# A change to a kernel

A Trainium2 kernel in raw Bass. Each change is traced through the code before it is run; then its result is given, and at the end why.

## The inputs

From the reference program:

~~~python
kernel_name = 'mk_prb_d1_jaxref_r4_0f5a1b'
~~~

The reference program's inputs, by name, type and shape:

~~~text
L0_attn_x: float32 [4, 1024, 256]
L0_attn_Wd_q_w: float32 [256, 128]
L0_attn_Wd_q_b: float32 [128]
L0_attn_Wu_q_w: float32 [128, 256]
L0_attn_Wu_q_b: float32 [256]
L0_attn_Wq_r_w: float32 [128, 256]
L0_attn_Wq_r_b: float32 [256]
L0_attn_Wk_r_w: float32 [256, 256]
L0_attn_Wk_r_b: float32 [256]
L0_attn_Wd_kv_w: float32 [256, 128]
L0_attn_Wd_kv_b: float32 [128]
L0_attn_Wu_k_w: float32 [128, 256]
L0_attn_Wu_k_b: float32 [256]
L0_attn_Wu_v_w: float32 [128, 256]
L0_attn_Wu_v_b: float32 [256]
L0_attn_Wo_w: float32 [256, 256]
L0_attn_Wo_b: float32 [256]
L0_ffn_gate_w: float32 [8, 256]
L0_ffn_ln_gamma: float32 [256]
L0_ffn_ln_beta: float32 [256]
L0_ffn_fc1s: float32 [8, 1024, 256]
L0_ffn_b1s: float32 [8, 1024]
L0_ffn_fc2s: float32 [8, 256, 1024]
L0_ffn_b2s: float32 [8, 256]
~~~

## The kernel

This version passes the check below. Parts that the changes do not touch are left out, as marked.

~~~python
from contextlib import ExitStack
import numpy as np
import concourse.bass as bass
from concourse import mybir
F32 = mybir.dt.float32
BF16 = mybir.dt.bfloat16
I32 = mybir.dt.int32
U32 = mybir.dt.uint32
ALU = mybir.AluOpType
ACT = mybir.ActivationFunctionType
AX = mybir.AxisListType
P = 128
B, S, D = 4, 1024, 256
TOK = B * S
H, HD = 16, 16
LAT = 128
SCALE = float(np.float32(1.0) / np.sqrt(np.float32(H + LAT + LAT)))
E, FF = 8, 1024
KEEP = TOK // E
EPS = 1e-5
CH = 512
NCH = TOK // CH
TPC = CH // P
NT = TOK // P
KB = D // P
ROW = D + E
RUN = TOK // 16
G4 = 4
NG = H // G4
KT = S // P
QT = S // P
VW = HD + 1
ARENA = 18688
TERMS = 6
PAIR = HD // 2
KROWS = TERMS * HD
AUG = KROWS + 3
BISECT = 26
LO, HI = 32, 16
def rope_tables():
    pos = np.arange(S, dtype=np.float32)[:, None]
    ids = np.arange(D // 2, dtype=np.float32)
    theta = (np.float32(10000.0) ** (np.float32(-2.0) * ids)) / np.float32(D // 2)
    r = (pos * theta[None, :].astype(np.float32)).astype(np.float32)
    return np.cos(r).T.astype(np.float32), -np.sin(r).T.astype(np.float32), np.sin(r).T.astype(np.float32)
def constants():
    i = np.arange(P)
    same = i[:, None] // 16 == i[None, :] // 16
    parts = [np.eye(P), same, same & (i[:, None] < i[None, :]), np.tile(np.arange(LO), (P, 1)), i[:, None]]
    return np.ascontiguousarray(np.concatenate([p.astype(np.float32) for p in parts] + list(rope_tables()), 1))
class Chain:
    def __init__(self, eng, sem):
        self.eng, self.sem, self.base, self.k = eng, sem, 0, 0
    def start(self, base):
        self.base, self.k = base, 0
    def __call__(self, ins):
        ins.then_inc(self.sem, 1)
        self.k += 1
        self.eng.wait_ge(self.sem, self.base + self.k)
    def end(self, n):
        assert self.k == n, (self.k, n)
        return self.base + n
SLOTS = 3
SPARE = 4
def side_stream(g, first, last):
    early = []
    if not (first and g == 0):
        early += [("norm", 0), ("norm", 1)]
        if g == 0:
            early += [("turn", n) for n in range(4)] + [("out", n) for n in range(4)]
    nxt = [] if last and g == NG - 1 else [("max", n) for n in range(2 * G4 * QT)]
    lead = 4 if nxt else 0
    seq = nxt[:lead] + early + nxt[lead:] + ([("neg",)] if nxt else [])
    steps = G4 * KT
    out = [[[] for _ in range(SLOTS)] for _ in range(steps)]
    per = max(2.0, len(seq) / (steps - SPARE))
    at = 0
    for st in range(steps):
        take = min(len(seq), int(per * (st + 1) + 1e-6)) - at
        places = {0: [], 1: [2], 2: [1, 2], 3: [0, 1, 2]}[take]
        for p in places:
            out[st][p].append(seq[at])
            at += 1
    assert at == len(seq)
    return out
def uses(first, last):
    return [sum(len(p) for st in side_stream(g, first, last) for p in st) for g in range(NG)]
def program(nc, x, wdq, wdkv, wuq, wqr, wkr, wuk, wuv, wo, cols, buv, bo, gate, fc1, b1, fc2, b2, const,
            acc, table, qk, out):
    ctx = ExitStack()
    with ctx:
        def sb(name, shape, dt=F32):
            return ctx.enter_context(nc.sbuf_tensor(name, shape, dt))
        def sem(name):
            return ctx.enter_context(nc.semaphore(name))
        consts = sb("consts", [P, 3 * P + LO + 1 + 3 * S])
        ident, same, before = (consts[:, n * P:(n + 1) * P] for n in range(3))
# ... lines 98 to 114 left out
        V = sb("V", [P, NT, H, VW])
        Vg = sb("Vg", [P, 2, KT, G4, VW])
        marks = sb("marks", [P, RUN])
        idx = sb("idx", [P, E, 4], U32)
        scores = sb("scores", [P, RUN])
# ... lines 120 to 135 left out
        fc2_s = [flat[:, n * 4096 + 2048:(n + 1) * 4096].rearrange("p (k d) -> p k d", k=FF // P) for n in range(2)]
# ... lines 137 to 141 left out
        at = [0]
        def view(n, dt=F32):
            a = arena[:, at[0]:at[0] + n]
            at[0] += n
            assert at[0] <= ARENA, at[0]
            return a if dt == F32 else a.bitcast(dt)
# ... lines 148 to 153 left out
        at[0] = after_xnT
# ... lines 155 to 158 left out
        at[0] = 0
# ... lines 160 to 171 left out
        wtok = view(RUN).rearrange("p (t e) -> p t e", t=NT)
        tok = view(E * 2 * HI).rearrange("p (e w l) -> p e w l", e=E, w=2)
        idx32 = view(E * HI, U32).rearrange("p (e l) -> p e l", e=E)
        at[0] = 0
        hT = view(FF // P * KEEP).rearrange("p (f s) -> p f s", f=FF // P)
# ... lines 177 to 179 left out
        res = view(2 * 4 * D).rearrange("p (c s d) -> p c s d", c=2, s=4)
        b2_s = view(2 * D).rearrange("p (c d) -> p c d", c=2)
        b1_s = view(2 * FF // P).rearrange("p (c f) -> p c f", c=2)
        hmax = view(2 * G4 * QT)
        nmax = view(G4 * QT)
        rsum = view(2 * 16).rearrange("p (c t h) -> p c t h", c=2, t=4)
        nrest = view(P)[0:G4 * QT, :]
        nparts = view(3 * P // 2, BF16)[0:G4 * QT, :].rearrange("p (r q) -> p r q", r=3)
        assert at[0] <= ARENA - 2 * 4096, at[0]
        at[0] = 0
        accb = view(QT * D).rearrange("p (t d) -> p t d", t=QT)
        outs = view(QT * D).rearrange("p (t d) -> p t d", t=QT)
        O = view(QT * D).rearrange("p (t d) -> p t d", t=QT)
        OT = view(KB * S).rearrange("p (k t) -> p k t", k=KB)
        pvs = view(S)
        qkb = [qkbuf[:, n, :, :, :] for n in range(2)]
        qkb += [arena[:, ARENA - (2 - n) * 4096:ARENA - (1 - n) * 4096].bitcast(BF16).rearrange("p (o h s) -> p o h s", o=2, h=G4)
                for n in range(2)]
        PS = ctx.enter_context(nc.psum_tensor("PS", [P, 8, 512], F32))
        names = """w_in x_in0 x_in1 mv_done rstd_done xn_done rows_done base_done xnT_ready xnT_done lg_ready lg_done
            acc_out0 acc_out1 tab_out0 tab_out1 s_in tanh_done
            cnt_ready cnt_sum ct_ready ct_done kr_ready qr_ready qc_ready kc_ready v_ready kr_done qr_done qc_done
            kc_done v_done added cast1 cast2 resid parts_done qk_out0 qk_out1 parts_free res_free
            sum_ready sums_done pos_ready pos_done oh_done hi_done tok_ready tok_done idx_in wcol_ready wcol_done wcol_out
            fc_in0 fc_in1 got_in0 got_in1 wsel_done yT_ready yT_done hT_ready hT_done o_ready o_done o_out0 o_out1
            qk_in0 qk_in1 qk_in2 qk_in3 aug_in ones_rows_done side_ready side_done nmax_done sc_ready exp_done pv_ready pv_done
            vg_done accb_in accb_done out_out ones_done dve_chain pool_chain""".split()
        s = {n: sem(n) for n in names}
        block = ctx.enter_context(nc.Block())
        LEAD = 2 * G4 * QT + 1
        U_FIRST, U_MID = sum(uses(True, False)), sum(uses(False, False))
        def side_base(b):
            if isinstance(b, int):
                return LEAD if b == 0 else LEAD + U_FIRST + (b - 1) * U_MID
            return b * U_MID + (LEAD + U_FIRST - U_MID)
        assert LEAD % 2 == 1 and U_FIRST % 2 == 0 and U_MID % 2 == 0
        def flat_stream(g, first, last):
            return [u for st in side_stream(g, first, last) for p in st for u in p]
        def before_group(g, first):
            return sum(uses(first, False)[:g])
        EARLY = 10
        TAIL = side_base(B - 1) + sum(uses(False, True))
        tail_uses = [("norm", 0), ("norm", 1)] + [("turn", n) for n in range(4)] + [("out", n) for n in range(4)]
        @block.sync
        def _(sp):
# ... lines 225 to 254 left out
            def load_expert(e, cc):
                sem_in = s[f"fc_in{cc}"]
                one = bass.ds(e, 1)
                sp.dma_start(fc1_s[cc], fc1[one, :, :].rearrange("e (k p) f -> p (e k) f", p=P)).then_inc(sem_in, 16)
                sp.dma_start(fc2_s[cc], fc2[one, :, :].rearrange("e (k p) d -> p (e k) d", p=P)).then_inc(sem_in, 16)
            def load_biases(e, cc):
                sem_in = s[f"fc_in{cc}"]
                one = bass.ds(e, 1)
                sp.dma_start(b1_s[:, cc, :], b1[one, :, :].rearrange("e p f -> (e p) f")).then_inc(sem_in, 16)
                sp.dma_start(b2_s[:, cc, :], b2[one, :].rearrange("e d -> (e d)").partition_broadcast(P)).then_inc(sem_in, 16)
# ... lines 265 to 274 left out
                                sp.dma_start(dst, parts[:, cc, o, r, eo, :]).then_inc(s[f"qk_out{cc}"], 16)
                    sp.wait_ge(s[f"qk_out{cc}"], b * 192 + 192)
                    sp.sem_inc(s["parts_free"], 1)
            sp.wait_ge(s["wcol_done"], 1)
            with nc.allow_non_contiguous_dma(reason="eight scores of a token"):
                sp.dma_start(table[:, D:ROW].rearrange("(t p) e -> p t e", p=P), wtok).then_inc(s["wcol_out"], 16)
            sp.wait_ge(s["tok_done"], 1)
            for q in range(4):
                sp.dma_start(idx[LO * q:LO * (q + 1), :, :], idx32[0:LO, :, 4 * q:4 * q + 4]).then_inc(s["idx_in"], 16)
            def load_qk(b, g):
                sem_in = s[f"qk_in{g}"]
                for eo in range(2):
                    row = eo * KROWS // 2
                    for n0, n in ((0, 3), (3, 2), (5, 1)):
                        src = qk[0, bass.ds(b, 1), eo, g * G4:(g + 1) * G4, 0:n, :, :].rearrange("b h r j t -> (b r j) h t")
                        lo = row + n0 * PAIR
                        sp.dma_start(qkb[g][lo:lo + n * PAIR, 0, :, :], src).then_inc(sem_in, 16)
                    for n, part in enumerate((0, 0, 0, 1, 1, 2)):
                        src = qk[1, bass.ds(b, 1), eo, g * G4:(g + 1) * G4, part, :, :].rearrange("b h j t -> (b j) h t")
                        lo = row + n * PAIR
                        sp.dma_start(qkb[g][lo:lo + PAIR, 1, :, :], src).then_inc(sem_in, 16)
            for c in range(2):
                sp.wait_ge(s[f"qk_out{c}"], 192 * (NCH // 2))
            sp.wait_ge(s["parts_done"], 2 * NCH + 4)
            sp.wait_ge(s["idx_in"], 64)
            load_biases(0, 0)
            load_biases(1, 1)
            for g in range(NG):
                load_qk(0, g)
            with sp.Fori(0, E // 2 - 1) as h:
                for cc in range(2):
# ... lines 306 to 309 left out
            def load_aug(g, count):
                sp.wait_ge(s["side_done"], count)
                for part in range(3):
                    sp.dma_start(qkb[g][KROWS + part:KROWS + part + 1, 0, :, :].rearrange("p h (t q) -> p (h t) q", q=P),
                                 nparts[:, part, :]).then_inc(s["aug_in"], 16)
            load_aug(0, LEAD)
            def attend_row(b, first, last):
                for g in range(NG):
                    if g == 0 and not first:
                        sp.dma_start(accb, acc[bass.ds((b - 1) * S, S), :].rearrange("(t p) d -> p t d", p=P)).then_inc(s["accb_in"], 16)
                    if g == 2 and not first:
                        sp.wait_ge(s["side_done"], side_base(b) + before_group(1, first))
                        sp.dma_start(out[bass.ds((b - 1) * S, S), :].rearrange("(t p) d -> p t d", p=P), outs).then_inc(s["out_out"], 16)
                    if not (last and g == NG - 1):
                        load_aug((g + 1) % NG, side_base(b) + before_group(g + 1, first))
                    if g == 3 and not first:
                        sp.wait_ge(s["out_out"], b * 16)
                    if not last:
                        sp.wait_ge(s["sc_ready"], (b * NG + g + 1) * (G4 * KT))
                        load_qk(b + 1, g)
# ... lines 330 to 352 left out
            def rsqrt(cc, which):
                chain(nc.gpsimd.tensor_tensor(out=ve[:, cc, which, :], in0=mv[:, cc, which, :, 1], in1=eps[:, :], op=ALU.add))
                nc.gpsimd.tensor_tensor(out=rstd[:, cc, which, :], in0=ve[:, cc, which, :], in1=minus_half[:, :],
                                        op=ALU.pow).then_inc(s["rstd_done"], 1)
# ... lines 357 to 389 left out
            def gather(e):
                cc = e % 2
                if e >= 2:
                    pool.wait_ge(s["yT_ready"], e - 1)
                    pool.wait_ge(s["wsel_done"], e - 1)
                for sl in range(4):
                    nc.gpsimd.indirect_dma_start(got[:, cc, sl, :], None, table,
                                                 bass.IndirectOffsetOnAxis(ap=idx[:, e, sl:sl + 1], axis=0)).then_inc(s[f"got_in{cc}"], 16)
# ... lines 398 to 420 left out
            def add_bias(b):
                pool.wait_ge(s["accb_in"], b * 16)
                nc.gpsimd.tensor_tensor(out=accb, in0=accb, in1=b_o[:, :].unsqueeze(1).broadcast_to([P, QT, D]),
                                        op=ALU.add).then_inc(s["accb_done"], 1)
            def values_row(b, first):
                for g in range(NG):
                    if not (first and g < 2):
                        pool.wait_ge(s["pv_ready"], (b * NG + g - 1) * KT)
                    nc.gpsimd.tensor_copy(Vg[:, g % 2, :, :, :], V[:, bass.ds(b * KT, KT), g * G4:(g + 1) * G4, :]).then_inc(s["vg_done"], 1)
                    if g == 0 and not first:
                        add_bias(b)
# ... lines 432 to 437 left out
        def _(act):
            act.sem_inc(s["xnT_done"], 2)
            act.sem_inc(s["lg_done"], 2)
            with act.Fori(0, NCH // 2) as b:
                for cc in range(2):
                    c = b * 2 + cc
                    act.wait_ge(s["xnT_ready"], c + 3)
                    nc.scalar.activation(xnT[:, :, bass.ds(c * CH, CH)], PS[:, 2 * cc:2 * cc + 2, :], ACT.Copy).then_inc(s["xnT_done"], 1)
                    act.wait_ge(s["lg_ready"], c + 1)
                    nc.scalar.activation(logits[:, bass.ds(c * CH, CH)], PS[0:E, 4 + cc, :], ACT.Copy).then_inc(s["lg_done"], 1)
            act.wait_ge(s["s_in"], 16)
            nc.scalar.activation(scores[:, :], scores[:, :], ACT.Tanh).then_inc(s["tanh_done"], 1)
            for c in range(2):
                act.wait_ge(s[f"tab_out{c}"], 16 * (NCH // 2))
                act.wait_ge(s[f"acc_out{c}"], 16 * (NCH // 2))
            with act.Fori(0, NCH // 2) as b:
                for cc in range(2):
                    c = b * 2 + cc
                    act.wait_ge(s["ct_ready"], c + 1)
                    act.wait_ge(s["v_ready"], c + 1)
                    nc.scalar.activation(ctq, PS[:, 0, :], ACT.Identity, bias=b_dq)
                    nc.scalar.activation(ctkv, PS[:, 1, :], ACT.Identity, bias=b_dkv).then_inc(s["ct_done"], 1)
                    act.wait_ge(s["parts_free"], c + 1)
                    for o in range(2):
                        act.wait_ge(s["added"], c * 2 + o + 1)
                        nc.scalar.activation(parts[:, cc, o, 0, :, :], full[:, cc, o, :, :], ACT.Copy).then_inc(s["cast1"], 1)
                    for o in range(2):
                        act.wait_ge(s["resid"], c * 2 + o + 1)
                        nc.scalar.activation(parts[:, cc, o, 1, :, :], full[:, cc, o, :, :], ACT.Copy).then_inc(s["cast2"], 1)
            with act.Fori(0, E // 2) as h:
                for cc in range(2):
                    e = h * 2 + cc
                    act.wait_ge(s[f"fc_in{cc}"], h * 64 + 64)
                    for f in range(FF // P):
                        act.wait_ge(s["hT_ready"], e * 8 + f + 1)
                        if f == 0:
                            act.wait_ge(s["o_ready"], e + 1)
                        nc.scalar.activation(hT[:, f, :], PS[:, 2 + f % 2, :], ACT.Gelu_apprx_tanh,
                                             bias=b1_s[:, cc, f:f + 1]).then_inc(s["hT_done"], 1)
            def attend_row(b, first, last):
                for g in range(NG):
                    n = b * NG + g
                    for st in range(G4 * KT):
                        kt, j = divmod(st, G4)
                        act.wait_ge(s["sc_ready"], n * (G4 * KT) + st + 1)
                        if not (first and g == 0 and kt < 2):
                            act.wait_ge(s["pv_ready"], n * KT + kt - 1)
                        nc.scalar.activation(expP[:, kt % 2, j, :], PS[:, 2 * (st % 2):2 * (st % 2) + 2, :],
                                             ACT.Exp, scale=SCALE).then_inc(s["exp_done"], 1)
                    act.wait_ge(s["pv_ready"], n * KT + KT)
                    if not (first and g == 0):
                        at_norm = flat_stream(g, first, last).index(("norm", 1)) + 1
                        act.wait_ge(s["side_ready"], side_base(b) + before_group(g, first) + at_norm)
                    nc.scalar.activation(pvs, PS[:, 4:6, :], ACT.Copy).then_inc(s["pv_done"], 1)
            for c in range(2):
                act.wait_ge(s[f"o_out{c}"], 64 * E // 2)
            attend_row(0, True, False)
            with act.Fori(1, B - 1) as b:
                attend_row(b, False, False)
            attend_row(B - 1, False, True)
        @block.vector
        def _(dve):
            chain = Chain(dve, s["dve_chain"])
            dve.sem_inc(s["kc_done"], 1)
            dve.sem_inc(s["v_done"], 1)
            dve.sem_inc(s["o_done"], 1)
# ... lines 504 to 507 left out
            NORM = 2
            def stats(src, cc, which):
                for t in range(TPC):
                    last = nc.vector.bn_stats(stat[:, which, t, :], src[:, cc, t, :])
                chain(last)
                nc.vector.memset(held[:, :], 0.0)
                for t in range(TPC):
                    last = nc.vector.bn_aggr(mv[:, cc, which, t, :], stat[:, which, t, :])
                last.then_inc(s["mv_done"], 1)
# ... lines 517 to 543 left out
            def probe_start():
                chain(nc.vector.tensor_tensor(out=cand[:, :], in0=thr[:, :], in1=step[:, :], op=ALU.add))
                nc.vector.tensor_scalar(marks[:, :], scores[:, :], cand[:, :], None, ALU.is_ge, ALU.add,
                                        accum_out=cnt[:, :]).then_inc(s["cnt_ready"], 1)
            def probe_end(n):
                dve.wait_ge(s["cnt_sum"], n)
                chain(nc.vector.tensor_scalar(cand[:, :], PS[:, 7, 0:1], float(KEEP), step[:, :], ALU.is_ge, ALU.mult))
                nc.vector.tensor_tensor(out=thr[:, :], in0=thr[:, :], in1=cand[:, :], op=ALU.add)
                chain(nc.vector.tensor_scalar(step[:, :], step[:, :], 0.5, None, ALU.mult))
            PROBE = 3
# ... lines 554 to 579 left out
                    def combine(o, banks, bias):
                        for eo in range(2):
                            last = nc.vector.scalar_tensor_tensor(out=full[:, cc, o, eo, :], in0=PS[:, banks[eo], :], scalar=bias[eo],
                                                                  in1=tu[:, cc, o, 0, eo, :], op0=ALU.add, op1=ALU.add)
                        return last
# ... lines 585 to 651 left out
            with dve.Fori(0, E // 2) as h:
                for cc in range(2):
# ... lines 654 to 656 left out
                    for k in range(KB):
                        last = nc.vector.tensor_scalar(yT[:, k, :], PS[:, k, :], gamma[k], beta[k], ALU.mult, ALU.add)
                    last.then_inc(s["yT_done"], 1)
                    dve.wait_ge(s[f"fc_in{cc}"], h * 64 + 64)
                    dve.wait_ge(s["wsel_done"], e + 1)
                    dve.wait_ge(s["res_free"], e + 1)
                    dve.wait_ge(s["o_ready"], e + 2)
                    chain(nc.vector.tensor_tensor(out=res[:, cc, :, :], in0=PS[:, 4:8, 0:D],
                                                  in1=b2_s[:, cc, :].unsqueeze(1).broadcast_to([P, 4, D]), op=ALU.add))
                    for sl in range(4):
                        last = nc.vector.tensor_scalar(res[:, cc, sl, :], res[:, cc, sl, :], wsel[:, cc, sl:sl + 1], None, ALU.mult)
# ... lines 668 to 670 left out
            for g in range(NG):
                last = nc.vector.memset(qkb[g][KROWS:AUG, 1, :, :], 1.0)
            last.then_inc(s["ones_rows_done"], 1)
            def run_side(seq, count, parity, g, row):
                for k, u in enumerate(seq):
                    bank = 6 + (parity + k) % 2
                    dve.wait_ge(s["side_ready"], count + k + 1)
                    if u[0] == "max":
                        nc.vector.tensor_reduce(hmax[:, u[1]:u[1] + 1], PS[:, bank, :], AX.X, ALU.max).then_inc(s["side_done"], 1)
                        if u[1] == 2 * G4 * QT - 1:
                            dve.wait_ge(s["side_done"], count + k + 1)
                            nc.vector.tensor_reduce(nmax, hmax.rearrange("p (t k) -> p t k", k=2), AX.X, ALU.max,
                                                    negate=True).then_inc(s["nmax_done"], 1)
                    elif u[0] == "neg":
                        m = PS[0:G4 * QT, bank, 0:P]
                        chain(nc.vector.tensor_copy(nparts[:, 0, :], m))
                        chain(nc.vector.tensor_tensor(out=nrest, in0=m, in1=nparts[:, 0, :], op=ALU.subtract))
                        chain(nc.vector.tensor_copy(nparts[:, 1, :], nrest))
                        nc.vector.tensor_tensor(out=nparts[:, 2, :], in0=nrest, in1=nparts[:, 1, :], op=ALU.subtract).then_inc(s["side_done"], 1)
                    elif u[0] == "norm":
                        half, pg = u[1], (g - 1) % NG
                        o4 = PS[:, bank, :].rearrange("p (t h d) -> p t h d", t=4, h=G4)
                        dst = O[:, half * 4:half * 4 + 4, pg * G4 * HD:(pg + 1) * G4 * HD].rearrange("p t (h d) -> p t h d", h=G4)
                        chain(nc.vector.reciprocal(rsum[:, half, :, :], o4[:, :, :, HD]))
                        nc.vector.tensor_tensor(out=dst, in0=o4[:, :, :, 0:HD], in1=rsum[:, half, :, :].unsqueeze(3).broadcast_to([P, 4, G4, HD]),
                                                op=ALU.mult).then_inc(s["side_done"], 1)
                    elif u[0] == "turn":
                        kb, half = divmod(u[1], 2)
                        nc.vector.tensor_copy(OT[:, kb, half * 512:(half + 1) * 512], PS[:, bank, :]).then_inc(s["side_done"], 1)
                    else:
                        if u[1] == 0:
                            dve.wait_ge(s["accb_done"], row)
                        i = u[1]
                        nc.vector.tensor_tensor(out=outs[:, 2 * i:2 * i + 2, :], in0=PS[:, bank, :].rearrange("p (t d) -> p t d", t=2),
                                                in1=accb[:, 2 * i:2 * i + 2, :], op=ALU.add).then_inc(s["side_done"], 1)
            lead_uses = [("max", n) for n in range(2 * G4 * QT)] + [("neg",)]
            chain.start(done)
            run_side(lead_uses, 0, 0, 0, None)
            done = chain.end(3)
            for c in range(2):
                dve.wait_ge(s[f"o_out{c}"], 64 * E // 2)
            def chained(first, last):
                kinds = [u[0] for g in range(NG) for u in flat_stream(g, first, last)]
                return 3 * kinds.count("neg") + kinds.count("norm")
            C_FIRST, C_MID, C_LAST = chained(True, False), chained(False, False), chained(False, True)
            def attend_row(b, first, last):
                chain.start(done if first else b * C_MID + (done + C_FIRST - C_MID))
                for g in range(NG):
                    ahead = before_group(g, first)
                    run_side(flat_stream(g, first, last), side_base(b) + ahead, 1 + ahead, g, b)
                chain.end(chained(first, last))
            attend_row(0, True, False)
# ... lines 723 to 728 left out
        def _(pe):
# ... lines 730 to 748 left out
            def count(n):
                pe.wait_ge(s["cnt_ready"], n)
                mm(PS[:, 7, 0:1], same, cnt[:, :], start=True, stop=True).then_inc(s["cnt_sum"], 1)
# ... lines 752 to 758 left out
                    def xT(k):
                        return xnT[:, k, bass.ds(c * CH, CH)]
                    def single(bank, w, src):
                        return mm(PS[:, bank, :], w, src, start=True, stop=True)
# ... lines 763 to 809 left out
            with pe.Fori(0, E // 2) as h:
                for cc in range(2):
# ... lines 812 to 824 left out
                        for k in range(KB):
                            last = mm(PS[:, 2 + f % 2, :], fc1_s[cc][:, k, f * P:(f + 1) * P], yT[:, k, :], start=k == 0, stop=k == KB - 1)
                        last.then_inc(s["hT_ready"], 1)
                    pe.wait_ge(s["o_done"], e + 1)
                    for sl in range(4):
                        for f in range(FF // P):
                            if sl == 0:
                                pe.wait_ge(s["hT_done"], e * 8 + f + 1)
                            last = mm(PS[:, 4 + sl, 0:D], hT[:, f, sl * P:(sl + 1) * P], fc2_s[cc][:, f, :], start=f == 0, stop=f == FF // P - 1)
                    last.then_inc(s["o_ready"], 1)
            def side_use(u, count, parity, g, n):
                bank = 6 + parity % 2
                if not (isinstance(count, int) and count < 2):
                    pe.wait_ge(s["side_done"], count - 1)
                if u[0] == "max":
                    q, k = (qkb[(g + 1) % NG][0:KROWS, o, :, :] for o in range(2))
                    j, rest = divmod(u[1], 2 * QT)
                    qt, half = divmod(rest, 2)
                    ins = mm(PS[:, bank, :], q[:, j, qt * P:(qt + 1) * P], k[:, j, half * 512:(half + 1) * 512], start=True, stop=True)
                elif u[0] == "neg":
                    pe.wait_ge(s["nmax_done"], n + 2)
                    ins = nc.tensor.transpose(PS[0:G4 * QT, bank, 0:P], nmax, ident)
                elif u[0] == "norm":
                    if u[1] == 0:
                        pe.wait_ge(s["pv_done"], n)
                    for t in range(4):
                        q0 = (u[1] * 4 + t) * P
                        ins = nc.tensor.transpose(PS[:, bank, t * P:(t + 1) * P], pvs[:, q0:q0 + P], ident)
                elif u[0] == "turn":
                    if u[1] == 0:
                        pe.wait_ge(s["side_done"], count)
                    kb, half = divmod(u[1], 2)
                    for t in range(4):
                        ins = nc.tensor.transpose(PS[:, bank, t * P:(t + 1) * P], O[:, half * 4 + t, kb * P:(kb + 1) * P], ident)
                else:
                    if u[1] == 0:
                        pe.wait_ge(s["side_done"], count)
                    for t in range(2):
                        q0 = (u[1] * 2 + t) * P
                        for kb in range(KB):
                            ins = mm(PS[:, bank, t * D:(t + 1) * D], OT[:, kb, q0:q0 + P], w_o[:, kb, :], start=kb == 0, stop=kb == KB - 1)
                ins.then_inc(s["side_ready"], 1)
            pe.wait_ge(s["qk_in0"], 18 * 16)
            pe.wait_ge(s["o_done"], E + 1)
            pe.wait_ge(s["ones_rows_done"], 1)
            for n, u in enumerate([("max", n) for n in range(2 * G4 * QT)] + [("neg",)]):
                side_use(u, n, n, NG - 1, -1)
            def values(g, n, kt, quarter, first):
                if quarter == 0:
                    pe.wait_ge(s["exp_done"], n * (G4 * KT) + (kt + 1) * G4)
                    if kt == 0:
                        pe.wait_ge(s["vg_done"], n + 1)
                        if not (first and g == 0):
                            pe.wait_ge(s["pv_done"], n)
                half, q0 = quarter // 2, quarter % 2 * 256
                for j in range(G4):
                    ins = mm(PS[LO * j:LO * j + VW, 4 + half, q0:q0 + 256], Vg[:, g % 2, kt, j, :], expP[:, kt % 2, j, quarter * 256:(quarter + 1) * 256],
                             start=kt == 0 and q0 == 0, stop=kt == KT - 1, skip_group_check=True)
                if quarter == 3:
                    ins.then_inc(s["pv_ready"], 1)
            def attend_row(b, first, last):
                for g in range(NG):
                    n = b * NG + g
                    k = before_group(g, first)
                    pe.wait_ge(s["aug_in"], n * 48 + 48)
                    if not (last and g == NG - 1):
                        pe.wait_ge(s[f"qk_in{(g + 1) % NG}"], (b + (g + 1) // NG) * 288 + 288)
                    for st, places in enumerate(side_stream(g, first, last)):
                        kt, j = divmod(st, G4)
                        for place, todo in enumerate(places):
                            if place == 1:
                                if not (first and g == 0 and st < 2):
                                    pe.wait_ge(s["exp_done"], n * (G4 * KT) + st - 1)
                                for half in range(2):
                                    ins = mm(PS[:, 2 * (st % 2) + half, :], qkb[g][0:AUG, 1, j, kt * P:(kt + 1) * P],
                                             qkb[g][0:AUG, 0, j, half * 512:(half + 1) * 512], start=True, stop=True)
                                ins.then_inc(s["sc_ready"], 1)
                            if place == 2 and kt > 0:
                                values(g, n, kt - 1, j, first)
                            for u in todo:
                                side_use(u, side_base(b) + k, 1 + k, g, n)
                                k += 1
                    for quarter in range(4):
                        values(g, n, KT - 1, quarter, first)
            attend_row(0, True, False)
            with pe.Fori(1, B - 1) as b:
                attend_row(b, False, False)
            attend_row(B - 1, False, True)
            for k, u in enumerate(tail_uses):
                side_use(u, TAIL + k, TAIL + k, 0, B * NG)
def kernel(**inputs):
    import concourse.bacc as bacc
    from concourse.bass_utils import run_bass_kernel_spmd
    a = {n.removeprefix("L0_"): np.asarray(v) for n, v in inputs.items()}
    def apart(w):
        return np.ascontiguousarray(np.concatenate([w[..., 0::2], w[..., 1::2]], -1))
    def halves(v):
        return np.ascontiguousarray(v.reshape(2, P).T)
    cols = [a["attn_Wd_q_b"][:, None], a["attn_Wd_kv_b"][:, None]]
    cols += [halves(apart(a[f"attn_{n}_b"])) for n in ("Wu_q", "Wq_r", "Wk_r", "Wu_k")]
    cols += [halves(a["ffn_ln_gamma"]), halves(a["ffn_ln_beta"])]
    arrays = {
        "x": a["attn_x"].reshape(TOK, D), "wdq": a["attn_Wd_q_w"], "wdkv": a["attn_Wd_kv_w"],
        "wuq": apart(a["attn_Wu_q_w"]), "wqr": apart(a["attn_Wq_r_w"]), "wkr": apart(a["attn_Wk_r_w"]), "wuk": apart(a["attn_Wu_k_w"]),
        "wuv": a["attn_Wu_v_w"], "wo": a["attn_Wo_w"], "cols": np.concatenate(cols, 1), "buv": a["attn_Wu_v_b"], "bo": a["attn_Wo_b"],
        "gate": a["ffn_gate_w"].T, "fc1": a["ffn_fc1s"].transpose(0, 2, 1),
        "b1": a["ffn_b1s"].reshape(E, FF // P, P).transpose(0, 2, 1), "fc2": a["ffn_fc2s"].transpose(0, 2, 1), "b2": a["ffn_b2s"],
        "const": constants(),
    }
    arrays = {n: np.ascontiguousarray(v) for n, v in arrays.items()}
    nc = bacc.Bacc("TRN2", target_bir_lowering=False, num_devices=1)
    aps = [nc.dram_tensor(n, v.shape, mybir.dt.from_np(v.dtype), kind="ExternalInput").ap() for n, v in arrays.items()]
    acc = nc.dram_tensor("acc", (TOK, D), F32, kind="Internal").ap()
    table = nc.dram_tensor("table", (TOK, ROW), F32, kind="Internal").ap()
    qk = nc.dram_tensor("qk", (2, B, 2, H, 3, PAIR, S), BF16, kind="Internal").ap()
    out = nc.dram_tensor("out", (B, S, D), F32, kind="ExternalOutput").ap()
    program(nc, *aps, acc, table, qk, out.rearrange("b s d -> (b s) d"))
    result = run_bass_kernel_spmd(nc, [arrays], core_ids=[0])
    return result.results[0]["out"]
~~~

## The check

Each version is built for the chip and then run in the instruction-level simulator with its race detector on. The run must end, and the outputs must be finite and agree with the reference within bounds. A version can fail by a data race, a semaphore race, a deadlock, NaN or inf, wrong values, a read of memory that it has not written, or a refusal by the build. The simulator fills memory that was never written with NaN and refuses most reads of bytes that still belong to an earlier tile. The race detector takes semaphore waits and drains, with what follows from them, as order. Queue order serves between TensorE's matmuls and transposes, except in the row-tile case below; on another engine it does not order a compute instruction's write after an earlier compute instruction's read, whatever the distance. It also counts as data races, when nothing orders them, two engines on one PSUM bank and 32-partition quadrant, reads included; two matmuls from different row tiles of one tiling mode into one bank and quadrant; and two Pool instructions in which different Q7 cores both read or both write the same 16 partitions, the cores being counted from each operand's start partition. A wait on an engine's compute instruction covers its earlier compute instructions. Most reads of SBUF or PSUM bytes last written under another tensor's name are refused, padding included.

## Change 1, to the kernel above

~~~diff
--- before.py
+++ after.py
@@ -61,22 +61,29 @@
         assert self.k == n, (self.k, n)
         return self.base + n
 SLOTS = 3
-SPARE = 4
+MAXES = 2 * G4 * QT
+AHEAD = 12
 def side_stream(g, first, last):
-    early = []
-    if not (first and g == 0):
-        early += [("norm", 0), ("norm", 1)]
-        if g == 0:
-            early += [("turn", n) for n in range(4)] + [("out", n) for n in range(4)]
-    nxt = [] if last and g == NG - 1 else [("max", n) for n in range(2 * G4 * QT)]
-    lead = 4 if nxt else 0
-    seq = nxt[:lead] + early + nxt[lead:] + ([("neg",)] if nxt else [])
     steps = G4 * KT
+    more = [] if last and g == NG - 1 else [("max", n, 1) for n in range(AHEAD, MAXES)]
+    late = [("neg",)] if more else []
+    if not (last and g >= NG - 2):
+        late = [("max", 0, 2), ("max", 1, 2)] + late + [("max", n, 2) for n in range(2, AHEAD)]
+    early = [] if first and g == 0 else [("norm", 0), ("norm", 1)]
+    if g == 0 and not first:
+        early += more[16:18] + [("turn", n) for n in range(4)]
+        seq = more[:16] + early + more[18:] + late
+    else:
+        if g == 1 and not first:
+            early += [("out", n) for n in range(4)]
+        seq = more[:16] + early + more[16:] + late
+    begin = 0 if more else 8
+    busy = steps - begin - (0 if len(late) > 1 or not more else AHEAD // 2)
     out = [[[] for _ in range(SLOTS)] for _ in range(steps)]
-    per = max(2.0, len(seq) / (steps - SPARE))
+    per = len(seq) / busy
     at = 0
-    for st in range(steps):
-        take = min(len(seq), int(per * (st + 1) + 1e-6)) - at
+    for st in range(begin, steps):
+        take = min(len(seq), int(per * (st - begin + 1) + 1e-6)) - at
         places = {0: [], 1: [2], 2: [1, 2], 3: [0, 1, 2]}[take]
         for p in places:
             out[st][p].append(seq[at])
@@ -180,7 +187,7 @@
         res = view(2 * 4 * D).rearrange("p (c s d) -> p c s d", c=2, s=4)
         b2_s = view(2 * D).rearrange("p (c d) -> p c d", c=2)
         b1_s = view(2 * FF // P).rearrange("p (c f) -> p c f", c=2)
-        hmax = view(2 * G4 * QT)
+        hmax = view(2 * MAXES).rearrange("p (c n) -> p c n", c=2)
         nmax = view(G4 * QT)
         rsum = view(2 * 16).rearrange("p (c t h) -> p c t h", c=2, t=4)
         nrest = view(P)[0:G4 * QT, :]
@@ -202,11 +209,13 @@
             kc_done v_done added cast1 cast2 resid parts_done qk_out0 qk_out1 parts_free res_free
             sum_ready sums_done pos_ready pos_done oh_done hi_done tok_ready tok_done idx_in wcol_ready wcol_done wcol_out
             fc_in0 fc_in1 got_in0 got_in1 wsel_done yT_ready yT_done hT_ready hT_done o_ready o_done o_out0 o_out1
-            qk_in0 qk_in1 qk_in2 qk_in3 aug_in ones_rows_done side_ready side_done nmax_done sc_ready exp_done pv_ready pv_done
+            qk_in0 qk_in1 qk_in2 qk_in3 aug_in ones_rows_done side_ready side_done nmax_done sc_ready exp_done pv_half pv_ready pv_done
             vg_done accb_in accb_done out_out ones_done dve_chain pool_chain""".split()
         s = {n: sem(n) for n in names}
         block = ctx.enter_context(nc.Block())
-        LEAD = 2 * G4 * QT + 1
+        PER_EXPERT = MAXES // E
+        lead_uses = [("max", 0, 2), ("max", 1, 2), ("neg",)] + [("max", n, 2) for n in range(2, AHEAD)]
+        LEAD = MAXES + len(lead_uses)
         U_FIRST, U_MID = sum(uses(True, False)), sum(uses(False, False))
         def side_base(b):
             if isinstance(b, int):
@@ -217,7 +226,8 @@
             return [u for st in side_stream(g, first, last) for p in st for u in p]
         def before_group(g, first):
             return sum(uses(first, False)[:g])
-        EARLY = 10
+        def at_neg(g, first, last):
+            return before_group(g, first) + flat_stream(g, first, last).index(("neg",)) + 1
         TAIL = side_base(B - 1) + sum(uses(False, True))
         tail_uses = [("norm", 0), ("norm", 1)] + [("turn", n) for n in range(4)] + [("out", n) for n in range(4)]
         @block.sync
@@ -275,12 +285,6 @@
                                 sp.dma_start(dst, parts[:, cc, o, r, eo, :]).then_inc(s[f"qk_out{cc}"], 16)
                     sp.wait_ge(s[f"qk_out{cc}"], b * 192 + 192)
                     sp.sem_inc(s["parts_free"], 1)
-            sp.wait_ge(s["wcol_done"], 1)
-            with nc.allow_non_contiguous_dma(reason="eight scores of a token"):
-                sp.dma_start(table[:, D:ROW].rearrange("(t p) e -> p t e", p=P), wtok).then_inc(s["wcol_out"], 16)
-            sp.wait_ge(s["tok_done"], 1)
-            for q in range(4):
-                sp.dma_start(idx[LO * q:LO * (q + 1), :, :], idx32[0:LO, :, 4 * q:4 * q + 4]).then_inc(s["idx_in"], 16)
             def load_qk(b, g):
                 sem_in = s[f"qk_in{g}"]
                 for eo in range(2):
@@ -296,10 +300,18 @@
             for c in range(2):
                 sp.wait_ge(s[f"qk_out{c}"], 192 * (NCH // 2))
             sp.wait_ge(s["parts_done"], 2 * NCH + 4)
+            for g in range(2):
+                load_qk(0, g)
+            sp.wait_ge(s["wcol_done"], 1)
+            with nc.allow_non_contiguous_dma(reason="eight scores of a token"):
+                sp.dma_start(table[:, D:ROW].rearrange("(t p) e -> p t e", p=P), wtok).then_inc(s["wcol_out"], 16)
+            sp.wait_ge(s["tok_done"], 1)
+            for q in range(4):
+                sp.dma_start(idx[LO * q:LO * (q + 1), :, :], idx32[0:LO, :, 4 * q:4 * q + 4]).then_inc(s["idx_in"], 16)
             sp.wait_ge(s["idx_in"], 64)
             load_biases(0, 0)
             load_biases(1, 1)
-            for g in range(NG):
+            for g in range(2, NG):
                 load_qk(0, g)
             with sp.Fori(0, E // 2 - 1) as h:
                 for cc in range(2):
@@ -312,16 +324,16 @@
                 for part in range(3):
                     sp.dma_start(qkb[g][KROWS + part:KROWS + part + 1, 0, :, :].rearrange("p h (t q) -> p (h t) q", q=P),
                                  nparts[:, part, :]).then_inc(s["aug_in"], 16)
-            load_aug(0, LEAD)
+            load_aug(0, MAXES + 3)
             def attend_row(b, first, last):
                 for g in range(NG):
                     if g == 0 and not first:
                         sp.dma_start(accb, acc[bass.ds((b - 1) * S, S), :].rearrange("(t p) d -> p t d", p=P)).then_inc(s["accb_in"], 16)
                     if g == 2 and not first:
-                        sp.wait_ge(s["side_done"], side_base(b) + before_group(1, first))
+                        sp.wait_ge(s["side_done"], side_base(b) + before_group(2, first))
                         sp.dma_start(out[bass.ds((b - 1) * S, S), :].rearrange("(t p) d -> p t d", p=P), outs).then_inc(s["out_out"], 16)
                     if not (last and g == NG - 1):
-                        load_aug((g + 1) % NG, side_base(b) + before_group(g + 1, first))
+                        load_aug((g + 1) % NG, side_base(b) + at_neg(g, first, last))
                     if g == 3 and not first:
                         sp.wait_ge(s["out_out"], b * 16)
                     if not last:
@@ -474,6 +486,12 @@
                             act.wait_ge(s["o_ready"], e + 1)
                         nc.scalar.activation(hT[:, f, :], PS[:, 2 + f % 2, :], ACT.Gelu_apprx_tanh,
                                              bias=b1_s[:, cc, f:f + 1]).then_inc(s["hT_done"], 1)
+            def outputs(n, half):
+                if half == 0:
+                    act.wait_ge(s["pv_half"], n)
+                else:
+                    act.wait_ge(s["pv_ready"], n * KT)
+                nc.scalar.activation(pvs[:, half * 512:(half + 1) * 512], PS[:, 4 + half, :], ACT.Copy).then_inc(s["pv_done"], 1)
             def attend_row(b, first, last):
                 for g in range(NG):
                     n = b * NG + g
@@ -484,17 +502,16 @@
                             act.wait_ge(s["pv_ready"], n * KT + kt - 1)
                         nc.scalar.activation(expP[:, kt % 2, j, :], PS[:, 2 * (st % 2):2 * (st % 2) + 2, :],
                                              ACT.Exp, scale=SCALE).then_inc(s["exp_done"], 1)
-                    act.wait_ge(s["pv_ready"], n * KT + KT)
-                    if not (first and g == 0):
-                        at_norm = flat_stream(g, first, last).index(("norm", 1)) + 1
-                        act.wait_ge(s["side_ready"], side_base(b) + before_group(g, first) + at_norm)
-                    nc.scalar.activation(pvs, PS[:, 4:6, :], ACT.Copy).then_inc(s["pv_done"], 1)
+                        if not (first and g == 0) and st in (2, 4):
+                            outputs(n, st // 2 - 1)
             for c in range(2):
                 act.wait_ge(s[f"o_out{c}"], 64 * E // 2)
             attend_row(0, True, False)
             with act.Fori(1, B - 1) as b:
                 attend_row(b, False, False)
             attend_row(B - 1, False, True)
+            for half in range(2):
+                outputs(B * NG, half)
         @block.vector
         def _(dve):
             chain = Chain(dve, s["dve_chain"])
@@ -657,11 +674,15 @@
                     for k in range(KB):
                         last = nc.vector.tensor_scalar(yT[:, k, :], PS[:, k, :], gamma[k], beta[k], ALU.mult, ALU.add)
                     last.then_inc(s["yT_done"], 1)
+                    for i in range(PER_EXPERT):
+                        dve.wait_ge(s["side_ready"], e * PER_EXPERT + i + 1)
+                        nc.vector.tensor_reduce(hmax[:, 0, bass.ds(e * PER_EXPERT + i, 1)], PS[:, 6 + i % 2, :], AX.X,
+                                                ALU.max).then_inc(s["side_done"], 1)
                     dve.wait_ge(s[f"fc_in{cc}"], h * 64 + 64)
                     dve.wait_ge(s["wsel_done"], e + 1)
                     dve.wait_ge(s["res_free"], e + 1)
                     dve.wait_ge(s["o_ready"], e + 2)
-                    chain(nc.vector.tensor_tensor(out=res[:, cc, :, :], in0=PS[:, 4:8, 0:D],
+                    chain(nc.vector.tensor_tensor(out=res[:, cc, :, :], in0=PS[:, 4:6, :].rearrange("p a (b d) -> p (a b) d", b=2),
                                                   in1=b2_s[:, cc, :].unsqueeze(1).broadcast_to([P, 4, D]), op=ALU.add))
                     for sl in range(4):
                         last = nc.vector.tensor_scalar(res[:, cc, sl, :], res[:, cc, sl, :], wsel[:, cc, sl:sl + 1], None, ALU.mult)
@@ -671,16 +692,20 @@
             for g in range(NG):
                 last = nc.vector.memset(qkb[g][KROWS:AUG, 1, :, :], 1.0)
             last.then_inc(s["ones_rows_done"], 1)
+            def negate_maxima(which, count):
+                dve.wait_ge(s["side_done"], count)
+                nc.vector.tensor_reduce(nmax, hmax[:, which, :].rearrange("p (t k) -> p t k", k=2), AX.X, ALU.max, negate=True).then_inc(s["nmax_done"], 1)
             def run_side(seq, count, parity, g, row):
                 for k, u in enumerate(seq):
                     bank = 6 + (parity + k) % 2
                     dve.wait_ge(s["side_ready"], count + k + 1)
                     if u[0] == "max":
-                        nc.vector.tensor_reduce(hmax[:, u[1]:u[1] + 1], PS[:, bank, :], AX.X, ALU.max).then_inc(s["side_done"], 1)
-                        if u[1] == 2 * G4 * QT - 1:
-                            dve.wait_ge(s["side_done"], count + k + 1)
-                            nc.vector.tensor_reduce(nmax, hmax.rearrange("p (t k) -> p t k", k=2), AX.X, ALU.max,
-                                                    negate=True).then_inc(s["nmax_done"], 1)
+                        which = (g + u[2]) % 2
+                        nc.vector.tensor_reduce(hmax[:, which, u[1]:u[1] + 1], PS[:, bank, :], AX.X, ALU.max).then_inc(s["side_done"], 1)
+                        if u == ("max", 0, 2):
+                            negate_maxima(1 - which, count + k)
+                        elif u[1] == MAXES - 1 and seq[k + 1] == ("neg",):
+                            negate_maxima(which, count + k + 1)
                     elif u[0] == "neg":
                         m = PS[0:G4 * QT, bank, 0:P]
                         chain(nc.vector.tensor_copy(nparts[:, 0, :], m))
@@ -703,9 +728,8 @@
                         i = u[1]
                         nc.vector.tensor_tensor(out=outs[:, 2 * i:2 * i + 2, :], in0=PS[:, bank, :].rearrange("p (t d) -> p t d", t=2),
                                                 in1=accb[:, 2 * i:2 * i + 2, :], op=ALU.add).then_inc(s["side_done"], 1)
-            lead_uses = [("max", n) for n in range(2 * G4 * QT)] + [("neg",)]
             chain.start(done)
-            run_side(lead_uses, 0, 0, 0, None)
+            run_side(lead_uses, MAXES, 0, NG - 1, None)
             done = chain.end(3)
             for c in range(2):
                 dve.wait_ge(s[f"o_out{c}"], 64 * E // 2)
@@ -825,19 +849,28 @@
                         for k in range(KB):
                             last = mm(PS[:, 2 + f % 2, :], fc1_s[cc][:, k, f * P:(f + 1) * P], yT[:, k, :], start=k == 0, stop=k == KB - 1)
                         last.then_inc(s["hT_ready"], 1)
-                    pe.wait_ge(s["o_done"], e + 1)
+                        if f == 0:
+                            pe.wait_ge(s["o_done"], e + 1)
+                            pe.wait_ge(s["qk_in0"], 18 * 16)
+                        for i in range(f, f + 1):
+                            if i >= 2:
+                                pe.wait_ge(s["side_done"], e * PER_EXPERT + i - 1)
+                            qt, half = cc * QT // 2 + i // 2, i % 2
+                            q, k2 = (qkb[0][0:KROWS, o, bass.ds(h, 1), :].rearrange("p h s -> p (h s)") for o in range(2))
+                            mm(PS[:, 6 + i % 2, :], q[:, qt * P:(qt + 1) * P], k2[:, half * 512:(half + 1) * 512],
+                               start=True, stop=True).then_inc(s["side_ready"], 1)
                     for sl in range(4):
                         for f in range(FF // P):
                             if sl == 0:
                                 pe.wait_ge(s["hT_done"], e * 8 + f + 1)
-                            last = mm(PS[:, 4 + sl, 0:D], hT[:, f, sl * P:(sl + 1) * P], fc2_s[cc][:, f, :], start=f == 0, stop=f == FF // P - 1)
+                            last = mm(PS[:, 4 + sl // 2, sl % 2 * D:(sl % 2 + 1) * D], hT[:, f, sl * P:(sl + 1) * P], fc2_s[cc][:, f, :], start=f == 0, stop=f == FF // P - 1)
                     last.then_inc(s["o_ready"], 1)
             def side_use(u, count, parity, g, n):
                 bank = 6 + parity % 2
                 if not (isinstance(count, int) and count < 2):
                     pe.wait_ge(s["side_done"], count - 1)
                 if u[0] == "max":
-                    q, k = (qkb[(g + 1) % NG][0:KROWS, o, :, :] for o in range(2))
+                    q, k = (qkb[(g + u[2]) % NG][0:KROWS, o, :, :] for o in range(2))
                     j, rest = divmod(u[1], 2 * QT)
                     qt, half = divmod(rest, 2)
                     ins = mm(PS[:, bank, :], q[:, j, qt * P:(qt + 1) * P], k[:, j, half * 512:(half + 1) * 512], start=True, stop=True)
@@ -845,41 +878,42 @@
                     pe.wait_ge(s["nmax_done"], n + 2)
                     ins = nc.tensor.transpose(PS[0:G4 * QT, bank, 0:P], nmax, ident)
                 elif u[0] == "norm":
-                    if u[1] == 0:
-                        pe.wait_ge(s["pv_done"], n)
+                    pe.wait_ge(s["pv_done"], 2 * n - 1 + u[1])
                     for t in range(4):
                         q0 = (u[1] * 4 + t) * P
                         ins = nc.tensor.transpose(PS[:, bank, t * P:(t + 1) * P], pvs[:, q0:q0 + P], ident)
                 elif u[0] == "turn":
-                    if u[1] == 0:
+                    if u[1] == 0 and isinstance(count, int) and count >= TAIL:
                         pe.wait_ge(s["side_done"], count)
                     kb, half = divmod(u[1], 2)
                     for t in range(4):
                         ins = nc.tensor.transpose(PS[:, bank, t * P:(t + 1) * P], O[:, half * 4 + t, kb * P:(kb + 1) * P], ident)
                 else:
-                    if u[1] == 0:
+                    if u[1] == 0 and isinstance(count, int) and count >= TAIL:
                         pe.wait_ge(s["side_done"], count)
                     for t in range(2):
                         q0 = (u[1] * 2 + t) * P
                         for kb in range(KB):
                             ins = mm(PS[:, bank, t * D:(t + 1) * D], OT[:, kb, q0:q0 + P], w_o[:, kb, :], start=kb == 0, stop=kb == KB - 1)
                 ins.then_inc(s["side_ready"], 1)
-            pe.wait_ge(s["qk_in0"], 18 * 16)
+            pe.wait_ge(s["qk_in1"], 18 * 16)
             pe.wait_ge(s["o_done"], E + 1)
             pe.wait_ge(s["ones_rows_done"], 1)
-            for n, u in enumerate([("max", n) for n in range(2 * G4 * QT)] + [("neg",)]):
-                side_use(u, n, n, NG - 1, -1)
+            for k, u in enumerate(lead_uses):
+                side_use(u, MAXES + k, k, NG - 1, -1)
             def values(g, n, kt, quarter, first):
                 if quarter == 0:
                     pe.wait_ge(s["exp_done"], n * (G4 * KT) + (kt + 1) * G4)
                     if kt == 0:
                         pe.wait_ge(s["vg_done"], n + 1)
-                        if not (first and g == 0):
-                            pe.wait_ge(s["pv_done"], n)
+                if kt == 0 and quarter % 2 == 0 and not (first and g == 0):
+                    pe.wait_ge(s["pv_done"], 2 * n - 1 + quarter // 2)
                 half, q0 = quarter // 2, quarter % 2 * 256
                 for j in range(G4):
                     ins = mm(PS[LO * j:LO * j + VW, 4 + half, q0:q0 + 256], Vg[:, g % 2, kt, j, :], expP[:, kt % 2, j, quarter * 256:(quarter + 1) * 256],
                              start=kt == 0 and q0 == 0, stop=kt == KT - 1, skip_group_check=True)
+                if quarter == 1 and kt == KT - 1:
+                    ins.then_inc(s["pv_half"], 1)
                 if quarter == 3:
                     ins.then_inc(s["pv_ready"], 1)
             def attend_row(b, first, last):
@@ -887,8 +921,8 @@
                     n = b * NG + g
                     k = before_group(g, first)
                     pe.wait_ge(s["aug_in"], n * 48 + 48)
-                    if not (last and g == NG - 1):
-                        pe.wait_ge(s[f"qk_in{(g + 1) % NG}"], (b + (g + 1) // NG) * 288 + 288)
+                    if not (last and g >= NG - 2):
+                        pe.wait_ge(s[f"qk_in{(g + 2) % NG}"], (b + (g + 2) // NG) * 288 + 288)
                     for st, places in enumerate(side_stream(g, first, last)):
                         kt, j = divmod(st, G4)
                         for place, todo in enumerate(places):
@@ -901,15 +935,17 @@
                                 ins.then_inc(s["sc_ready"], 1)
                             if place == 2 and kt > 0:
                                 values(g, n, kt - 1, j, first)
+                            if place == 2 and kt == 0 and not (first and g == 0):
+                                values((g - 1) % NG, n - 1, KT - 1, j, first)
                             for u in todo:
                                 side_use(u, side_base(b) + k, 1 + k, g, n)
                                 k += 1
-                    for quarter in range(4):
-                        values(g, n, KT - 1, quarter, first)
             attend_row(0, True, False)
             with pe.Fori(1, B - 1) as b:
                 attend_row(b, False, False)
             attend_row(B - 1, False, True)
+            for quarter in range(4):
+                values(NG - 1, B * NG - 1, KT - 1, quarter, False)
             for k, u in enumerate(tail_uses):
                 side_use(u, TAIL + k, TAIL + k, 0, B * NG)
 def kernel(**inputs):
~~~

### Trace

1. The diff, in order.
- `side_stream`: `("max", n, d)` now names which group ahead; the first 12 maxes go one group early; `late`, `begin` and `busy` are new.
- `hmax`: two halves, 128 floats.
- Semaphore `pv_half`, `PER_EXPERT`=8, `lead_uses`, `LEAD`, `at_neg`; `EARLY` goes.
- SP: `load_qk(0, 0..1)` ahead of the `wtok` and `idx` DMAs; new counts in `load_aug` and in the `out` wait.
- ACT: `outputs` copies banks 4 and 5 into `pvs` half by half, in the next group.
- DVE and PE expert loops: eight maxes per expert in banks 6/7; fc2 results packed into banks 4/5.
- `negate_maxima`; PE `norm`/`turn`/`out` waits; the kt=7 values move into the next group.

2. Do counts and parity hold? `LEAD`=64+13=77, odd. First row: 65+67+67+67=266. Middle row: 71+71+67+67=276. Both even, so the assert passes. Last row: 71+71+55+2=199, so `TAIL`=77+266+552+199=1094. The last stream use is 1093 with parity 1+198, odd; the tail starts even, so banks alternate. Rates: 65/32, 71/32 and 55/26 all lie between 2 and 3, so `take` never exceeds 3. The last group has 2 uses over 24 steps, at st 19 and 31. `at == len(seq)` holds.

3. Does `hmax` fit? Elements: hT 4096, res 2048, b2_s 512, b1_s 16, hmax 128, nmax 32, rsum 32, nrest 128, nparts 192, a total of 7184. The limit is 18688-8192=10496. That leaves 3312 elements (13248 bytes) for the left-out views; the shapes used (yT 1024, got 2112, wsel 8) make 3144, total 10328, 672 bytes free. The exact left-out lines cannot be checked. The later views end at 9216, and hmax starts near 9816, so `pvs` does not touch it.

4. Expert loop, banks 6/7. For e=0, i=0,1 have no `side_done` wait, and `o_done` is pre-incremented to 1. Can DVE still read bank 7 from the bisection? fc1 reads yT, whose completion `yT_done` comes from a DVE instruction later than every routing read; that PE wait sits in lines 812-824, left out, but fc1 needs it already. For e=1, `wait_ge(s["o_done"], e + 1)`=2 follows DVE's reduces and res add of expert 0. For i=2, `side_done` >= e*8+1 frees bank 6; for i=7, e*8+6 frees bank 7. At e=7 the total reaches 64; lead use 64 waits for 63, which frees bank 6.

5. Does the new order in that loop block? DVE after yT waits `side_ready` e*8+i+1; PE issues max i right after hT matmul f=i. PE's i>=2 waits need reduces i-2 only. ACT's Gelu needs `o_ready` e+1, already given. DVE waits `o_ready` e+2 afterwards. No cycle.

6. Index agreement: PE uses qt=cc*4+i//2 and head h, so the slot is h*16+cc*8+i, equal to e*8+i. Rows 0:96 of `qkb[0]` are written by 18 DMAs, and `qk_in0` >= 288 is waited at f=0. Both operands are bf16 with fp32 output of 512 columns, one bank.

7. fc2 in banks 4/5: groups sl=0 and sl=1 share bank 4. Does the second start spoil the first? The Trainium skill's PSUM page says a start clears bits, not data; sl=0 has all eight f done by then. DVE's view `(a b) d` has strides 512 and 256, which merge, and the order matches sl. Moving the `o_done` wait to f=0 still precedes the first fc2 write.

8. Early `load_qk` for groups 0 and 1: DRAM `qk` is complete by the `qk_out` waits, and `parts_done` is still waited. Where `qkbuf` lies is left out, so whether it shares bytes with routing data cannot be decided. Groups 2 and 3, visibly in the arena, still wait `idx_in` 64.

9. `negate_maxima`. Lead: g=3, u[2]=2, which=1, so half 0 is negated after `side_done` >= 64, exactly the expert maxes. Neg is use 66, so `load_aug(0, 67)` is right. Group 0: `more` writes half 1, joining the lead's 12; ("max",0,2) writes half 0 and negates half 1 at count+k, after every max. Can half 0 be overwritten while negate still reads it? Its negate fed `nmax_done`, PE's neg waited for it, and DVE then waited for that neg's `side_ready`, which orders the write. Last row g=2: 63 is followed by neg, and half (2+1)%2=1 was started by group 1. `nmax_done` reaches n+2 each time.

10. Key loads. Group 0 waits `qk_in2` of row b, group 2 waits `qk_in0` of row b+1 (`(b+1)*288+288`), which SP issued after group 0's scores. Group 3's second-ahead maxes use `qkb[1]` of b+1, waited at its start. Old-row readers of `qkb[g]` all precede the scores of g. `nparts` is rewritten only after PE saw `aug_in` n*48+48.

11. Values and `pvs`. At n=1: PE st=0..3 writes kt=7 of group 0; quarter 1 gives `pv_half`=1, quarter 3 gives `pv_ready`=8. ACT copies bank 4 after exp st=2, bank 5 after exp st=4; `pv_done` becomes 1, then 2. PE's kt=0 quarter 0 (st=4) waits 1, quarter 2 (st=6) waits 2. Norm waits 2n-1 and 2n. Deadlock at st=4? Exp 4 needs score 4, issued before place 2. Exp 4 overwrites `expP` half 1 after `pv_ready`=8. Closed.

12. The removed ACT `side_ready` wait protected `pvs` from earlier norm transposes. Now `pv_half` n comes from a PE instruction later than group n-1's norms, and a wait covers PE's earlier instructions. At the tail, `pv_half`=16 and `pv_ready`=128 follow group 15's norms; tail norms wait 31 and 32.

13. Removed turn/out waits. Turn 0 at count c follows two maxes, norms at c-4 and c-3; `side_done` >= c-1 covers both. Out runs in group 1, long after the turns. `accb` reload waits via SP's before_group(2), and `outs` reuse is ordered by `out_out`, then accb load, `accb_done`. The tail keeps its explicit waits.

14. Vg: Pool writes for n after `pv_ready` (n-1)*8, so group n-2's kt=7 is finished. Chains: norm 1, neg 3, unchanged. `EARLY` has no printed use; left-out lines decide nothing here.

15. No printed line fails. The riskiest new access is ACT overwriting `pvs`, closed by `act.wait_ge(s["pv_half"], n)`; after it come the expert-loop bank 6 and 7 writes, closed by the `o_done` and `side_done` waits. What remains is the unseen place of `qkbuf` and the arena sum. The forecast is a pass.

Verdict before the run: it passes the check (chance of passing: 83 in 100).

### Result

The version deadlocked.

~~~text
DeadlockException: Deadlock detected!
simulate(): machine quiescent with 17 timeline(s) still parked — deadlock:
  core 0 I-11900: parked on SemWait { wait: SyncWait { sync_type: semaphore, id: 173, ant_name: Some("side_done"), wait_mode: sem_ge_imm, wait_value: Some(1103), wait_reg: None }, receive_overhead_ns: 12 }
  core 0 I-12083: parked on SemWait { wait: SyncWait { sync_type: semaphore, id: 96, ant_name: Some("barrier_Pool_Activation_PE_DVE_SP_gather"), wait_mode: sem_ge_imm, wait_value: Some(4), wait_reg: None }, receive_overhead_ns: 8 }
  core 0 I-2953: parked on SemWait { wait: SyncWait { sync_type: semaphore, id: 175, ant_name: Some("sc_ready"), wait_mode: sem_ge_imm, wait_value: Some(501), wait_reg: None }, receive_overhead_ns: 4 }
  core 0 I-5850: parked on SemWait { wait: SyncWait { sync_type: semaphore, id: 172, ant_name: Some("side_ready"), wait_mode: sem_ge_imm, wait_value: Some(1105), wait_reg: None }, receive_overhead_ns: 7 }
[cut]
~~~

## Trying a fix

The run stops in the last row's group 3. There `side_base(3)` is 77+266+2*276=895, and `before_group(3, first)` sums `uses(first, False)[:3]`, 71+71+67=209. PE's first `norm` therefore waits `side_done` >= 895+209-1=1103, and DVE waits `side_ready` >= 1105. Only 895+71+71+55=1092 uses precede that norm. PE is parked at st 19 after 500 scores, so ACT waits `sc_ready` 501. The barrier line is a consequence, and the rest of the message is cut. Before the change only the last group of a row depended on `last`; the new `if not (last and g >= NG - 2)` makes last-row group 2 twelve uses shorter. The prefix must follow `last` in both engines; `at_neg` should pass it too. `TAIL` already counts 199.

~~~diff
--- before.py
+++ after.py
@@ -225,8 +225,8 @@
         def flat_stream(g, first, last):
             return [u for st in side_stream(g, first, last) for p in st for u in p]
-        def before_group(g, first):
-            return sum(uses(first, False)[:g])
+        def before_group(g, first, last=False):
+            return sum(uses(first, last)[:g])
         def at_neg(g, first, last):
-            return before_group(g, first) + flat_stream(g, first, last).index(("neg",)) + 1
+            return before_group(g, first, last) + flat_stream(g, first, last).index(("neg",)) + 1
         TAIL = side_base(B - 1) + sum(uses(False, True))
         tail_uses = [("norm", 0), ("norm", 1)] + [("turn", n) for n in range(4)] + [("out", n) for n in range(4)]
@@ -741,5 +741,5 @@
                 chain.start(done if first else b * C_MID + (done + C_FIRST - C_MID))
                 for g in range(NG):
-                    ahead = before_group(g, first)
+                    ahead = before_group(g, first, last)
                     run_side(flat_stream(g, first, last), side_base(b) + ahead, 1 + ahead, g, b)
                 chain.end(chained(first, last))
@@ -920,5 +920,5 @@
                 for g in range(NG):
                     n = b * NG + g
-                    k = before_group(g, first)
+                    k = before_group(g, first, last)
                     pe.wait_ge(s["aug_in"], n * 48 + 48)
                     if not (last and g >= NG - 2):
~~~

Group 3 of the last row now starts at 1092 on both engines: PE waits 1091, DVE waits 1093, and the two norms end at `TAIL`=1094. Parity moves from 210 to 198, both even, so the banks still alternate into the tail. The prefixes before groups 0 to 2 are unchanged, so the default in the SP wait for group 2 is right. The tail runs for the first time; its left-out DVE and SP lines and any race report hidden by the deadlock are the remaining risk. Chance of passing: 84 in 100.

The patched version passed the check.

The pass confirms that group 3 of the last row and the tail now count alike; it was not run on a chip. The patch cures the fault, adds no wait and gives up no part of the change. In the last row `at_neg` is called for groups 0 to 2 only, where both sums agree, and in the other rows `last` is false, so the edit inside `at_neg` alters no value, and no run tested it alone. The SP wait at group 2 rightly keeps its default.

## Why change 1 failed

A wait can be met only if the increments that may come before it reach its count, so an offset must not exceed the number of uses that the schedule issues before it. The rule is read from the code: `side_base(b) + k` on PE and `side_base(b) + ahead` on DVE each stand for the uses issued so far.

The earlier kernel was safe with the same helper, because there only the last group depended on `last`, and in the last row the sum never included that group. A chip would hang too: the Trainium skill's page on debugging hangs names unsatisfiable semaphore waits as a usual cause.

The trace in hindsight. Step 2 went wrong. It asked "Do counts and parity hold?", totalled the last row rightly, and then put the last stream use at 1093 with parity 1+198. That takes the start of group 3 from the true sum, without evaluating `return sum(uses(first, False)[:g])`, the unchanged line that supplies it. The 55 for group 2 was already on the page beside the middle row's 67, and substituting g=3 in the helper would have shown the difference.

Step 15's "No printed line fails" is false for the same reason. Step 11 looked for a deadlock at st=4 of group 1 only; the last group was not run for its side uses. The bank alternation that step 2 claims survives by luck, since the excess of 12 is even. The totals and `TAIL`=1094 are right on recount, and so are the `at_neg` values and the count of the `out` wait, as the first two groups of the last row match a middle row.

To carry over. When a change makes a schedule's per-group counts depend on a flag in more groups, evaluate every unchanged prefix-sum helper that fixes that flag, for each group that follows a changed one (here the last group of the last row), and compare the wait values with the increments actually issued.
